# A change to a kernel

A Trainium2 kernel in raw Bass. Each change is traced through the code before it is run; then its result is given, and at the end why.

## The reference

~~~python
import numpy as np
import jax
import jax.numpy as jnp
def _softmax(x, axis=-1):
    return jax.nn.softmax(x, axis=axis)
def _gelu(x):
    return jax.nn.gelu(x, approximate=True)
def _silu(x):
    return jax.nn.silu(x)
def _sigmoid(x):
    return jax.nn.sigmoid(x)
def _layernorm(x, axis=-1, eps=1e-05):
    m = jnp.mean(x, axis=axis, keepdims=True)
    v = jnp.var(x, axis=axis, keepdims=True)
    return (x - m) / jnp.sqrt(v + eps)
def _scatter_add(tgt, idx, src, axis=0):
    return tgt.at[idx].add(src)
def _segment_sum(src, seg, n):
    return jax.ops.segment_sum(src, seg, n)
kernel_name = 'mk_sandwich_d1_jaxref_r8_1efdc5'
def setup_inputs(seed: int=0):
    np.random.seed(seed)
    _w = jnp.asarray
    def _L0_attn_setup():
        import jax, jax.numpy as jnp
        import numpy as np
        K_DIM = 64
        SQRT_K = float(np.sqrt(K_DIM))
        def build_metric(halves, diagonals_nk):
            H, K = diagonals_nk.shape
            iu, ju = np.triu_indices(K, k=1)
            m = jnp.zeros((H, K, K), dtype=halves.dtype).at[:, iu, ju].set(halves)
            m = m + m.transpose(0, 2, 1)
            d = np.arange(K)
            return m.at[:, d, d].set(diagonals_nk)
        key = jax.random.key(seed)
        ks = jax.random.split(key, 6)
        B, W, C, H = (2, 256, 128, 16)
        K = C // H
        return {'in_sequence_bwc': jax.random.normal(ks[0], (B, W, C), dtype=jnp.float32), 'projection_1nck': jax.random.normal(ks[1], (1, H, C, K), dtype=jnp.float32), 'halves': jax.random.normal(ks[2], (H, K * (K + 1) // 2 - K), dtype=jnp.float32), 'diagonals_nk': jax.random.normal(ks[3], (H, K), dtype=jnp.float32), 'mixer_w': jax.random.normal(ks[4], (C, C), dtype=jnp.float32), 'mixer_b': jax.random.normal(ks[5], (C,), dtype=jnp.float32)}
    _L0_attn_in = _L0_attn_setup()
    def _L0_ffn_setup():
        import jax, jax.numpy as jnp
        import numpy as np
        E = 8
        H = 128
        M = 256
        K = 2
        SE = 1
        BSZ, SEQ = (2, 128)
        W_SCALE = 0.02
        key = jax.random.key(seed)
        ks = jax.random.split(key, 9)
        return {'x': jax.random.normal(ks[0], (BSZ, SEQ, H), jnp.float32), 'gate_w': jax.random.normal(ks[1], (E, H), jnp.float32) * W_SCALE, 'beta': jnp.zeros((E,), jnp.float32), 'gate_proj_w': jax.random.normal(ks[2], (E, H, M), jnp.float32) * W_SCALE, 'up_proj_w': jax.random.normal(ks[3], (E, H, M), jnp.float32) * W_SCALE, 'down_proj_w': jax.random.normal(ks[4], (E, M, H), jnp.float32) * W_SCALE, 'shared_gate_w': jax.random.normal(ks[5], (SE, H, M), jnp.float32) * W_SCALE, 'shared_up_w': jax.random.normal(ks[6], (SE, H, M), jnp.float32) * W_SCALE, 'shared_down_w': jax.random.normal(ks[7], (SE, M, H), jnp.float32) * W_SCALE}
    _L0_ffn_in = _L0_ffn_setup()
    _d = {'L0_attn_in_sequence_bwc': _L0_attn_in['in_sequence_bwc'], 'L0_attn_projection_1nck': _L0_attn_in['projection_1nck'], 'L0_attn_halves': _L0_attn_in['halves'], 'L0_attn_diagonals_nk': _L0_attn_in['diagonals_nk'], 'L0_attn_mixer_w': _L0_attn_in['mixer_w'], 'L0_attn_mixer_b': _L0_attn_in['mixer_b'], 'L0_ffn_gate_w': _L0_ffn_in['gate_w'], 'L0_ffn_beta': _L0_ffn_in['beta'], 'L0_ffn_gate_proj_w': _L0_ffn_in['gate_proj_w'], 'L0_ffn_up_proj_w': _L0_ffn_in['up_proj_w'], 'L0_ffn_down_proj_w': _L0_ffn_in['down_proj_w'], 'L0_ffn_shared_gate_w': _L0_ffn_in['shared_gate_w'], 'L0_ffn_shared_up_w': _L0_ffn_in['shared_up_w'], 'L0_ffn_shared_down_w': _L0_ffn_in['shared_down_w']}
    _x0 = _d['L0_attn_in_sequence_bwc']
    _d['L0_attn_in_sequence_bwc'] = jax.random.normal(jax.random.fold_in(jax.random.key(seed), 1), (2, 2048, 128), dtype=_x0.dtype)
    del _x0
    return _d
def reference(L0_attn_in_sequence_bwc, L0_attn_projection_1nck, L0_attn_halves, L0_attn_diagonals_nk, L0_attn_mixer_w, L0_attn_mixer_b, L0_ffn_gate_w, L0_ffn_beta, L0_ffn_gate_proj_w, L0_ffn_up_proj_w, L0_ffn_down_proj_w, L0_ffn_shared_gate_w, L0_ffn_shared_up_w, L0_ffn_shared_down_w):
    def _L0_attn_ref(in_sequence_bwc, projection_1nck, halves, diagonals_nk, mixer_w, mixer_b):
        import jax, jax.numpy as jnp
        import numpy as np
        K_DIM = 64
        SQRT_K = float(np.sqrt(K_DIM))
        def build_metric(halves, diagonals_nk):
            H, K = diagonals_nk.shape
            iu, ju = np.triu_indices(K, k=1)
            m = jnp.zeros((H, K, K), dtype=halves.dtype).at[:, iu, ju].set(halves)
            m = m + m.transpose(0, 2, 1)
            d = np.arange(K)
            return m.at[:, d, d].set(diagonals_nk)
        B, W, C = in_sequence_bwc.shape
        metric_nkk = build_metric(halves, diagonals_nk)
        proj_nck = projection_1nck[0]
        proj_bnwk = jnp.einsum('bwc,nck->bnwk', in_sequence_bwc, proj_nck)
        pm_bnwk = jnp.einsum('bnwk,nkl->bnwl', proj_bnwk, metric_nkk)
        dots_bnww = jnp.einsum('bnwl,bnvl->bnwv', pm_bnwk, proj_bnwk)
        nudged_bnwk = jnp.einsum('bnwv,bnvk->bnwk', dots_bnww, proj_bnwk)
        nudged_bwc = nudged_bnwk.transpose(0, 2, 1, 3).reshape(B, W, C)
        return nudged_bwc @ mixer_w.T + mixer_b
    def _L0_ffn_ref(x, gate_w, beta, gate_proj_w, up_proj_w, down_proj_w, shared_gate_w, shared_up_w, shared_down_w):
        import jax, jax.numpy as jnp
        import numpy as np
        E = 8
        H = 128
        M = 256
        K = 2
        SE = 1
        BSZ, SEQ = (2, 128)
        W_SCALE = 0.02
        B0, S0, H0 = x.shape
        xt = x.reshape(-1, H0)
        B = xt.shape[0]
        logits = xt @ gate_w.T
        _, idx = jax.lax.top_k(logits + beta, K)
        probs = jax.nn.sigmoid(jnp.take_along_axis(logits, idx, axis=-1))
        c = jnp.zeros((B, E), xt.dtype).at[jnp.arange(B)[:, None], idx].add(probs)
        g = jnp.einsum('bh,ehm->bem', xt, gate_proj_w)
        u = jnp.einsum('bh,ehm->bem', xt, up_proj_w)
        h = jax.nn.silu(g) * u
        eo = jnp.einsum('bem,emh->beh', h, down_proj_w)
        combined = jnp.einsum('beh,be->bh', eo, c)
        sg = jnp.einsum('bh,ehm->bem', xt, shared_gate_w)
        su = jnp.einsum('bh,ehm->bem', xt, shared_up_w)
        sh = jax.nn.silu(sg) * su
        shared_out = jnp.einsum('bem,emh->beh', sh, shared_down_w).sum(axis=1)
        return (combined + shared_out).reshape(B0, S0, H0)
    x = L0_attn_in_sequence_bwc
    x = x + _layernorm(_L0_attn_ref(_layernorm(x, axis=-1), L0_attn_projection_1nck, L0_attn_halves, L0_attn_diagonals_nk, L0_attn_mixer_w, L0_attn_mixer_b), axis=-1)
    x = x + _layernorm(_L0_ffn_ref(_layernorm(x, axis=-1), L0_ffn_gate_w, L0_ffn_beta, L0_ffn_gate_proj_w, L0_ffn_up_proj_w, L0_ffn_down_proj_w, L0_ffn_shared_gate_w, L0_ffn_shared_up_w, L0_ffn_shared_down_w), axis=-1)
    return x
_drawn_inputs = setup_inputs
def setup_inputs(seed=0):
    import zlib
    import numpy as np
    out = dict(_drawn_inputs(seed))
    spreads = {'L0_ffn_beta': (0.0, 0.1)}
    factors = {}
    for name, (base, spread) in spreads.items():
        noise = np.random.default_rng([zlib.crc32(name.encode()), seed]).standard_normal(out[name].shape)
        drawn = base * np.exp(spread * noise) if base else spread * noise
        out[name] = jnp.asarray(drawn.astype(out[name].dtype))
    for name, factor in factors.items():
        out[name] = (out[name] * factor).astype(out[name].dtype)
    return out
~~~

## The kernel

This version passes the check below. Parts that the changes do not touch are left out, as marked.

~~~python
from contextlib import ExitStack
import concourse.bass as bass
from concourse import mybir
F32 = mybir.dt.float32
F32R = mybir.dt.float32r
# ... lines 6 to 11 stand in the diff
P = 128
G = 4
EPS = 1e-5
TOPK = 2
def build_sandwich(nc, x, proj, halves, diag, mixer_w, mixer_b, gate_w, beta,
                   wg, wu, wd, sg, su, sd, out):
    B, W, C = x.shape
    H, K = diag.shape
    E, _, M = wg.shape
    MC = M // P
    TPB = W // P
    QS = TPB // G
    STEPS = B * QS
    TILES = B * TPB
    T = B * W
    assert C == P and H * K == P and B == 2 and TOPK * M == 4 * P and STEPS == E
    REGION = T + P
    XN, W0, W1, DEST, ID, PS = 0, P, P + 1, P + 2, P + 3, P + 4
    SENT_ROW = P + 4
    ROW = 2 * P + 4
    ALL_ROWS = E * REGION
    UNROLL = 12
    FIRST = (T + (E - 1) * (P - 1)) // P
    SECOND = FIRST
    SLOTS = FIRST + SECOND
    EARLY = 5
    LATE = FIRST - UNROLL
    assert (EARLY * G * P - E * (P - 1)) // P >= UNROLL
    NOWHERE = ALL_ROWS + P
    SENT = 16 * G
    RING = 24
    GROUPS = -(-SLOTS // UNROLL)
    x_v = x.rearrange("b (p j) c -> p b j c", p=P)
    out_v = out.rearrange("b (p j) c -> p b j c", p=P)
    with ExitStack() as ctx:
        def sb(name, shape, dt=F32):
# ... lines 48 to 55 stand in the diff
        xnT = sb("xnT", [P, B, TPB * P])
        x1 = sb("x1", [P, B, TPB, C])
# ... lines 58 to 61 left out
        down = sb("down", [P, E + 1, MC, C])
        down_nmean = sb("down_nmean", [P, E + 1, MC])
        warm = sb("warm", [P, G * P], BF16)
        ident = sb("ident", [P, P])
# ... lines 66 to 73 left out
        bias_hi = sb("bias_hi", [2, C], F32R)
        bias_2 = sb("bias_2", [2, C], F32R)
# ... lines 76 to 80 left out
        empty_row = sb("empty_row", [P, ROW])
# ... lines 82 to 87 left out
        mix = sb("mix", [P, C])
        mixT = sb("mixT", [P, C])
# ... lines 90 to 97 left out
        gw = sb("gw", [E, C])
# ... lines 99 to 115 left out
        mv3 = [sb(f"mv3_{u}", [P, G, 2]) for u in range(2)]
        src = [sb(f"src{u}", [P, G, SENT_ROW]) for u in range(STEPS)]
        slot = [sb(f"slot{u}", [P, G], U32) for u in range(STEPS)]
        xT = [sb(f"xT{u}", [P, G * P]) for u in range(2)]
        silT = [sb(f"silT{a}", [P, G * P]) for a in range(MC)]
        xn_all = sb("xn_all", [P, 4, G, C])
        xn = [xn_all[:, u] for u in range(4)]
# ... lines 123 to 127 left out
        ix = sb("ix", [P, G, 8], U32)
# ... lines 129 to 143 left out
        step_of = [sb(f"step_of{n}", [1, E]) for n in range(4)]
        upto_e = sb("upto_e", [1, E + 1])
# ... lines 146 to 153 stand in the diff
        row_f = sb("row_f", [1, LATE])
        row_g = sb("row_g", [1, LATE])
        row_i = sb("row_i", [1, SLOTS], I32)
# ... lines 157 to 159 left out
        need_f = sb("need_f", [1, SECOND])
        need_i = sb("need_i", [1, SECOND], I32)
# ... lines 162 to 169 stand in the diff
        hid = [work[:, 2 + v // 2, v % 2, :] for v in range(6)]
        down_junk = work[:, 0, 0, :].rearrange("p (a c) -> p a c", a=MC)
        junk = [work[:, 1 + u].rearrange("p v (i c) -> p (v i) c", c=C) for u in range(2)]
        first_y = X
        bank = [ctx.enter_context(nc.psum_tensor(f"bank{i}", [P, 512], F32)) for i in range(8)]
# ... lines 175 to 185 left out
        xT_ps = ysh_ps = bank[2]
# ... lines 187 to 190 left out
        slot_ps = [bank[n] for n in (1, 3, 4, 5, 6, 7, 0, 2)]
# ... lines 192 to 226 left out
        x1_done = sem("x1_done")
# ... lines 228 to 230 left out
        xt_done = sem("xt_done")
        xT_tr = sem("xT_tr")
# ... lines 233 to 237 left out
        th_done = sem("th_done")
        prob_c = sem("prob_c")
# ... lines 240 to 245 stand in the diff
        hid_done = sem("hid_done")
        ysh_mm = sem("ysh_mm")
        ysh_done = sem("ysh_done")
        down_c = sem("down_c")
        empty_out = sem("empty_out")
        pads_out = sem("pads_out")
        high_pads = sem("high_pads")
# ... lines 253 to 257 left out
        ids_done = sem("ids_done")
        early_tables = sem("early_tables")
# ... lines 260 to 266 stand in the diff
        slot_mm = sem("slot_mm")
# ... lines 268 to 273 left out
        store_out = [sem(f"store_out{v}") for v in range(RING)]
# ... lines 275 to 286 left out
        def after(eng, s, value):
            if not isinstance(value, int) or value > 0:
                eng.wait_ge(s, value)
        def ring(r):
            return r % RING
        def uses(v):
            return len(range(v, SLOTS, RING))
        def group(j):
            return slice(j * UNROLL, min((j + 1) * UNROLL, SLOTS))
        def length(j):
            return min(UNROLL, SLOTS - j * UNROLL)
        def wait_tables(eng, j):
# ... lines 299 to 302 left out
            if (j + 1) * UNROLL > FIRST:
# ... lines 304 to 306 left out
        def tile(t, s, i):
            return t[:, s // QS, s % QS * G + i, :]
# ... lines 309 to 311 left out
        def _(sp):
# ... lines 313 to 325 left out
            sp.dma_start(gu_f[:, 0:E, M:2 * M], wu.rearrange("e h m -> h e m")).then_inc(gu_in, 16)
# ... lines 327 to 342 stand in the diff
            for r in range(UNROLL):
                load(r)
            pad_at = [sp.alloc_register(f"pad_at{e}") for e in range(TOPK * E)]
            sp.wait_ge(pad_ready, 1)
# ... lines 347 to 353 stand in the diff
            sp.wait_ge(pads_out, 16 * (E - 1))
            for r in range(UNROLL, SLOTS):
                if r % UNROLL == 0:
                    if (r // UNROLL + 1) * UNROLL > FIRST:
                        sp.wait_ge(second_tables, 1)
                    sp.reg_load(first_row[0:length(r // UNROLL)], row_i[0:1, group(r // UNROLL)])
                if r == FIRST:
                    sp.wait_ge(high_pads, 16 * (E - 1))
                if r >= FIRST:
                    b = r - FIRST
                    sp.wait_ge(first_landed, sp.value_load(need_i[0:1, b:b + 1], min_val=UNROLL, max_val=FIRST))
                load(r)
# ... lines 366 to 372 stand in the diff
                sp.dma_start(tiles(first_y, s)[:, 0:G // 2], res_v[:, s * G:s * G + G // 2, :]).then_inc(y_in[s], 16)
# ... lines 374 to 378 left out
        def _(gp):
            done = [0]
            def link(ins):
                done[0] += 1
                ins.then_inc(pool_chain, 1)
                gp.wait_ge(pool_chain, done[0])
            nc.gpsimd.memset(mhalf[:], -0.5)
            nc.gpsimd.memset(ucomp[:], 0.0).then_inc(zeroed, 1)
            link(nc.gpsimd.memset(ident[:], 0.0))
            link(nc.gpsimd.affine_select(out=ident[:], in_=ident[:], compare_op=ALU.not_equal, fill=1.0,
                                         base=0, pattern=[[-1, P]], channel_multiplier=1))
            nc.gpsimd.memset(ones_row[:], 1.0)
            nc.gpsimd.tensor_scalar(lower[:], ident[0:2, 0:1], 1.0, None, ALU.subtract)
            nc.gpsimd.tensor_scalar(centre[:], ident[:], 1.0 / P, None, ALU.subtract).then_inc(consts, 1)
# ... lines 393 to 410 left out
            for i in range(STEPS):
                nc.gpsimd.iota(src[i][:, :, ID:ID + 1].rearrange("p i a -> p (i a)").bitcast(I32), pattern=[[1, G]],
                               base=i * G, channel_multiplier=TILES).then_inc(ids_done, 1)
            def ln1(s):
                gp.wait_ge(mv1_done, s + 1)
                nc.gpsimd.tensor_scalar(nmean1[:, s, :], mv1[:, s, :, 0], -1.0, None, ALU.mult)
                gp.wait_ge(vpe1_done, s + 1)
# ... lines 418 to 422 left out
            gp.wait_ge(metric_in, 16 * K)
            nc.gpsimd.tensor_tensor(ubig[:].rearrange("p (h k) -> p h k", h=H),
                                    bc(ucomp[:], 1, [P, H, K]), headmask[:], ALU.mult).then_inc(metric_ready, 1)
            link(nc.gpsimd.tensor_scalar(iddiag[:], ident[:], dcomp[:], None, ALU.mult))
            gp.wait_ge(metric_ready, 1)
# ... lines 428 to 437 left out
            link(nc.gpsimd.memset(empty_row[:], 0.0))
            nc.gpsimd.memset(empty_row[:, DEST:ID + 1].bitcast(I32), NOWHERE).then_inc(route_consts, 1)
            ln1(QS + 1)
            def powers(i, lo=0, hi=2):
                u = i % 2
                if lo == 0:
                    gp.wait_ge(vpe3_done, i + 1)
                    after(gp, xt_done, (i - 1) * G)
                if hi == 2:
                    gp.wait_ge(vpe2_done, i + 2)
                    after(gp, x1_done, i * G)
# ... lines 449 to 451 left out
                else:
# ... lines 453 to 462 stand in the diff
            powers(0, lo=1)
# ... lines 464 to 468 left out
            def landed(r):
                gp.wait_ge(store_out[ring(r)], 16 * (r // RING + 1))
                gp.sem_inc(first_landed, 1)
            for r in range(FIRST):
# ... lines 473 to 479 stand in the diff
            for r in range(FIRST - 3, FIRST):
                landed(r)
            for r in range(FIRST, SLOTS):
                gp.wait_ge(sum2_done, r - FIRST + 1)
                nc.gpsimd.indirect_dma_start(
                    res_d, bass.IndirectOffsetOnAxis(ap=rowt[ring(r)][:, ID:ID + 1].bitcast(U32), axis=0),
                    rowt[ring(r)][:, PS:PS + P], None, bounds_check=T - 1, oob_is_err=False
                ).then_inc(store_out[ring(r)], 16)
            for n, (s, at, count) in enumerate(units[:ROOT]):
                u = n % 2
                after(gp, sum_done, n - 1)
                gp.wait_ge(sumsq4_done, n + 1)
                nc.gpsimd.tensor_scalar(vpe[u][:, 1, 0:count], sumsq[u][:, 0:count], 1.0 / P, EPS, ALU.mult,
                                        ALU.add).then_inc(ln4_c, 1)
                gp.wait_ge(ln4_c, 2 * n + 1)
# ... lines 495 to 497 left out
        def _(act):
# ... lines 499 to 507 left out
            def normalise(s, first, last):
                if first == 0:
                    act.wait_ge(ln1_done, s + 1)
                    after(act, gram_tr, s - 3)
                for i in range(first, last):
                    nc.scalar.activation(xn[s % 4][:, i, :], tile(X, s, i), ACT.Identity, bias=shift1[:, s, i:i + 1],
                                         scale=rstd1[:, s, i:i + 1]).then_inc(xn_done, 1)
            def weight_copy(n, dst, of):
                act.wait_ge(prep_mm, n)
                nc.scalar.activation(dst[:], of, ACT.Copy).then_inc(prep_sb, 1)
            def gram_copy(b):
                act.wait_ge(gram_done, b + 1)
                nc.scalar.activation(S_sb[b][:], S_ps[b], ACT.Copy).then_inc(chain_sb[b], 1)
            def chain_copy(b, n, dst):
                act.wait_ge(chain_mm[b], n)
                nc.scalar.activation(dst[b][:], chain_ps[b], ACT.Copy).then_inc(chain_sb[b], 1)
            def LT_copy():
                act.wait_ge(LT_mm, 1)
                nc.scalar.activation(LT[:], LT_ps, ACT.Copy).then_inc(LT_sb, 1)
            def squares(i):
                act.wait_ge(attn_mm, i + 1)
                after(act, vpe2_done, i - 1)
                for n in range(G):
                    last = nc.scalar.activation(junk[i % 2][:, n, :], attn_ps[i][:, n * P:(n + 1) * P], ACT.Square,
                                                accum_out=sumsq[i % 2][:, n:n + 1])
                last.then_inc(sumsq_done, 1)
            def xT_copy(i):
                act.wait_ge(xT_tr, i + 1)
                after(act, gu_mm, (i - 1) * MC)
                nc.scalar.activation(xT[i % 2][:], xT_ps[:, :], ACT.Copy).then_inc(xT_sb, 1)
            def tanh(i):
                act.wait_ge(lgb_done, i + 1)
                after(act, prob_c, (i - 1) * 2)
                nc.scalar.activation(th[i % 2][:], lg_ps, ACT.Tanh, scale=0.5).then_inc(th_done, 1)
            def silu(i, a):
                act.wait_ge(gu_mm, i * MC + a + 1)
                after(act, hid_done, (i - 1) * MC + a + 1)
                nc.scalar.activation(silT[a][:], gate_ps[a][:, :], ACT.Silu).then_inc(silu_done, 1)
            def ysh_copy(i):
                act.wait_ge(ysh_mm, i + 1)
                nc.scalar.activation(yshT[:, i, :], ysh_ps[:, :], ACT.Copy).then_inc(ysh_done, 1)
            def centre_down(e, n):
                for a in range(MC):
                    last = nc.scalar.activation(down_junk[:, a, :], down[:, e, a, :], ACT.Copy, scale=-1.0 / C,
                                                accum_out=down_nmean[:, e, a:a + 1])
                last.then_inc(down_c, 1)
                act.wait_ge(down_c, 2 * n + 1)
                for a in range(MC):
# ... lines 556 to 565 stand in the diff
                act.reg_load(gate_of[0:length(j)], exp_i[0:1, group(j)])
            def weight_copy_of(r):
                at = 0
                e = act.snap(gate_of[r % UNROLL], min_val=0, max_val=E - 1)
                nc.scalar.activation(wcur[r % COPIES][:, at:at + M],
                                     gu_f[:, bass.ds(e, 1), at:at + M].rearrange("p a m -> p (a m)"),
                                     ACT.Copy).then_inc(act_cur, 1)
            act.wait_ge(consts, 1)
            nc.scalar.activation(ones_r[:], ones_row[:], ACT.Copy)
# ... lines 575 to 585 left out
            squares(0)
            squares(1)
# ... lines 588 to 593 stand in the diff
            act.wait_ge(shared_in, 48)
            centre_down(E, 0)
            gram_copy(1)
            act.wait_ge(down_in, 16 * E)
# ... lines 598 to 603 stand in the diff
                    chain_copy(1, 3, R_sb)
                    chain_copy(1, 4, A_sb)
# ... lines 606 to 609 left out
                    for a in range(MC):
                        silu(i - 2, a)
# ... lines 612 to 617 stand in the diff
                    weight_copy_of(0)
                tanh(i)
# ... lines 620 to 627 left out
            row_copy(0)
            weight_copy_of(3)
            silu(STEPS - 1, 1)
            row_copy(1)
            def routed(r):
                if r < SLOTS:
# ... lines 634 to 641 stand in the diff
                    weight_copy_of(r + AHEAD)
            ysh_copy(DIRECT - 1)
            row_copy(2)
            for r in range(SLOTS):
                routed(r)
            for v in range(RING):
# ... lines 648 to 652 left out
            for n, (s, at, count) in enumerate(units):
                u = n % 2
                act.wait_ge(z_mm, n + 1)
                after(act, ln4_c, min(n - 1, ROOT) * 2)
                if n >= ROOT + 2:
                    act.wait_ge(newton_c, (n - 1 - ROOT) * 4)
                for i in range(count):
                    last = nc.scalar.activation(junk[u][:, i, :], z_ps[n][:, i * P:(i + 1) * P], ACT.Square,
                                                accum_out=sumsq[u][:, i:i + 1])
                last.then_inc(sumsq4_done, 1)
# ... lines 663 to 667 left out
        def _(dve):
            def stats1(s):
# ... lines 670 to 672 left out
                for i in range(G):
                    dve.wait_ge(st1_w, s * G + i + 1)
                    last = nc.vector.bn_aggr(mv1[:, s, i, :], st1[s % 2][:, i, :])
                last.then_inc(mv1_done, 1)
# ... lines 677 to 717 left out
            def residual(i):
                second_power(i)
                for n in range(G):
                    nc.vector.scalar_tensor_tensor(
                        out=tile(x1, i, n), in0=attn_ps[i][:, n * P:(n + 1) * P],
                        scalar=rstd[(i - 1) % 2][:, 1, n:n + 1], in1=tile(X, i, n), op0=ALU.mult, op1=ALU.add
                    ).then_inc(x1_done, 1)
                for n in range(G):
                    dve.wait_ge(x1_done, i * G + n + 1)
                    nc.vector.bn_stats(st3[i % 2][:, n, :], tile(x1, i, n)).then_inc(st3_w, 1)
                for n in range(G):
                    dve.wait_ge(st3_w, i * G + n + 1)
                    last = nc.vector.bn_aggr(mv3[i % 2][:, n, :], st3[i % 2][:, n, :])
                last.then_inc(mv3_done, 1)
                dve.wait_ge(mv3_done, i + 1)
                after(dve, rstd3_done, i - 1)
# ... lines 734 to 741 stand in the diff
                def link(ins, n):
                    ins.then_inc(choose_c, 1)
# ... lines 744 to 747 left out
                for n in range(G):
                    last = nc.vector.max(mx[:, n, :], lgb[:, n, :])
                link(last, 1)
                for n in range(G):
                    last = nc.vector.max_index(ix[:, n, :], mx[:, n, :], lgb[:, n, :])
                link(last, 2)
# ... lines 754 to 757 left out
                after(dve, prefix_mm, i)
# ... lines 759 to 764 left out
            def places(i):
                dve.wait_ge(prefix_mm, i + 1)
                nc.vector.tensor_tensor(place[:], pre_ps[:, 0:G, :], bc(carry[:], 1, [P, G, TOPK * E]),
                                        ALU.add).then_inc(place_c, 1)
                dve.wait_ge(prob_c, i * 2 + 2)
                nc.vector.tensor_scalar(src[i][:, :, W0:W1 + 1], weight[:], 0.5, 0.5, ALU.mult, ALU.add)
                dve.wait_ge(place_c, i * 3 + 1)
                nc.vector.tensor_tensor(picked[:].rearrange("p i k e -> p i (k e)"),
                                        chosen[:].rearrange("p i k e -> p i (k e)"), place[:], ALU.mult).then_inc(place_c, 1)
                dve.wait_ge(place_c, i * 3 + 2)
                with nc.allow_low_precision(reason="whole numbers below 2 ** 24"):
                    nc.vector.tensor_reduce(slot[i][:], picked[:, :, 0, :], axis=AX.X, op=ALU.add)
                    nc.vector.tensor_reduce(src[i][:, :, DEST:DEST + 1].rearrange("p i a -> p (i a)").bitcast(U32),
                                            picked[:, :, 1, :], axis=AX.X, op=ALU.add).then_inc(src_done, 1)
                nc.vector.tensor_tensor(carry[:], carry[:], pre_ps[:, G, :], ALU.add).then_inc(place_c, 1)
                dve.wait_ge(place_c, i * 3 + 3)
# ... lines 781 to 798 left out
            def early_rows():
# ... lines 800 to 805 left out
                nc.vector.tensor_scalar(upto_e[:, 1:E + 1], ends[0][:], float(UNROLL * P), None, ALU.min)
                link(nc.vector.tensor_tensor(early_past[:], bc(iota_r[:, 0:UNROLL], 2, [1, UNROLL, E]),
                                             bc(ends[0][:], 1, [1, UNROLL, E]), ALU.is_ge))
                nc.vector.tensor_tensor(taken[:, 0:E], upto_e[:, 1:E + 1], upto_e[:, 0:E], ALU.subtract)
                link(nc.vector.tensor_tensor(early_past_s[:], early_past[:], bc(step_of[0][:], 1, [1, UNROLL, E]),
# ... lines 811 to 822 left out
            def table_part(n):
# ... lines 824 to 844 left out
                elif n == 7:
                    nc.vector.tensor_reduce(row_f[:], past_s, axis=AX.X, op=ALU.add).then_inc(tab_c, 1)
# ... lines 847 to 852 left out
                elif n == 10:
                    nc.vector.tensor_reduce(exp_f[:], past, axis=AX.X, op=ALU.add).then_inc(tab_c, 1)
# ... lines 855 to 897 left out
            def up_copy(r):
                e = dve.snap(up_of[r % UNROLL], min_val=0, max_val=E - 1)
                nc.vector.tensor_copy(wcur[r % COPIES][:, M:2 * M],
                                      gu_f[:, bass.ds(e, 1), M:2 * M].rearrange("p a m -> p (a m)")).then_inc(dve_cur, 1)
# ... lines 902 to 948 left out
            def first_sum(r):
                row = rowt[ring(r)]
                nc.vector.tensor_scalar(row[:, PS:PS + P], slot_ps[r % 8][:, 0:C], row[:, W0:W0 + 1], None,
                                        ALU.mult).then_inc(first_done, 1)
            def second_sum(r):
                row = rowt[ring(r)]
                nc.vector.scalar_tensor_tensor(out=row[:, PS:PS + P], in0=slot_ps[r % 8][:, 0:C], scalar=row[:, W1:W1 + 1],
                                               in1=row[:, PS:PS + P], op0=ALU.mult, op1=ALU.add).then_inc(sum2_done, 1)
# ... lines 957 to 977 left out
            for n in range(UNITS + 3):
                if n >= 3:
# ... lines 980 to 1002 left out
                    for i in range(count):
                        last = nc.vector.scalar_tensor_tensor(
                            out=tile(first_y, s, at + i), in0=z_ps[m][:, i * P:(i + 1) * P],
                            scalar=rstd[u][:, 1, i:i + 1], in1=tile(x1, s, at + i), op0=ALU.mult, op1=ALU.add)
                    last.then_inc(sum_done, 1)
        @block.tensor
        def _(pe):
# ... lines 1010 to 1014 left out
            def weights():
                pe.wait_ge(attn_w_in, 48)
                nc.tensor.transpose(WT_ps, Wf, ident[:]).then_inc(prep_mm, 1)
                mm(mixT_ps, mix[:], centre[:], start=True, stop=True).then_inc(prep_mm, 1)
                mm(bias_ps, mixb[:].to_broadcast([P, 2]), centre[:], start=True, stop=True).then_inc(prep_mm, 1)
            def router_weights():
                pe.wait_ge(router_w_in, 32)
                nc.tensor.transpose(gwT_ps, gw[:], ident[0:E, 0:E]).then_inc(prep_mm, 1)
            def gram(s):
                b = s // QS
                for i in range(G):
                    pe.wait_ge(xn_done, s * G + i + 1)
                    last = mm(S_ps[b], xn[s % 4][:, i, :], xn[s % 4][:, i, :], start=s % QS == 0 and i == 0,
                              stop=i == G - 1, skip_group_check=True)
                    if s % QS == QS - 1 and i == G - 1:
                        last.then_inc(gram_done, 1)
                    if i == 0:
                        after(pe, xnT_done, s - 1)
                    last = nc.tensor.transpose(xnT_ps[s % 2][:, i * P:(i + 1) * P], xn[s % 4][:, i, :], ident[:])
                last.then_inc(gram_tr, 1)
# ... lines 1035 to 1037 left out
            def metric_T():
                pe.wait_ge(metric_ready, 1)
                nc.tensor.transpose(ubigT_ps, ubig[:], ident[:]).then_inc(ubigT_mm, 1)
# ... lines 1041 to 1044 left out
            def attention(i):
# ... lines 1046 to 1051 left out
                if i >= 2:
                    pe.wait_ge(x1_done, (i - 1) * G)
                mm(attn_ps[i][:, :], ones_r[:], bc(bias_2[:], 1, [2, G, C]), start=True, stop=False,
                   skip_group_check=True)
                for n in range(G):
                    at = (i % QS * G + n) * P
                    last = mm(attn_ps[i][:, n * P:(n + 1) * P], xnT[:, b, at:at + P], A_sb[b][:], start=False, stop=True,
                              skip_group_check=True)
                last.then_inc(attn_mm, 1)
# ... lines 1061 to 1081 left out
            def rows_T(i):
                for n in range(G):
                    pe.wait_ge(xt_done, i * G + n + 1)
# ... lines 1085 to 1091 stand in the diff
                after(pe, place_c, i * 3)
                for n in range(G):
                    last = mm(lg_ps[:, n, :], xT[i % 2][:, n * P:(n + 1) * P], gwT[:], start=True, stop=True)
                last.then_inc(logits_mm, 1)
            def prefix(i):
# ... lines 1097 to 1099 left out
                for n in range(G):
                    last = mm(pre_ps[:, n + 1:G + 1, :], ones_b[:], bc(mask[:, n, :], 1, [P, G - n, TOPK * E]),
                              start=False, stop=n == G - 1)
                last.then_inc(prefix_mm, 1)
            def shared(i, a, part):
# ... lines 1105 to 1110 left out
                if part == 0:
                    after(pe, silu_done, (i - 1) * MC + a + 1)
                else:
                    after(pe, hid_done, (i - 1) * MC + a + 1)
                at = part * M + a * P
                ps = (gate_ps, up_ps)[part][a]
                last = mm(ps[:, :], gu_f[:, E, at:at + P], xT[i % 2][:], start=True, stop=True)
                if part == 1:
                    last.then_inc(gu_mm, 1)
            def shared_down(i):
# ... lines 1121 to 1124 left out
                after(pe, ysh_done, i)
                for a in range(MC):
                    last = mm(ysh_ps[:, :], down[:, E, a, :], hT[i][a], start=a == 0, stop=a == MC - 1)
                last.then_inc(ysh_mm, 1)
# ... lines 1129 to 1135 left out
            for i in range(1, STEPS):
# ... lines 1137 to 1159 left out
                    shared(i - 1, 1, 0)
                prefix(i)
# ... lines 1162 to 1169 stand in the diff
                    pe.wait_ge(ysh_done, DIRECT)
# ... lines 1171 to 1183 stand in the diff
            def expert(r):
                return bass.ds(pe.snap(experts[r // UNROLL % 2][r % UNROLL], min_val=0, max_val=E - 1), 1)
            def load_experts(j):
                wait_tables(pe, j)
                pe.reg_load(experts[j % 2][0:length(j)], exp_i[0:1, group(j)])
# ... lines 1189 to 1194 stand in the diff
                    for n in range(2 * MC):
                        last = mm(slot_ps[r % 8][:, n * P:(n + 1) * P], wcur[r % COPIES][:, n * P:(n + 1) * P],
                                  xTr[r % 6][:], start=True, stop=True)
# ... lines 1198 to 1205 stand in the diff
                    pe.wait_ge(slot_hid, n + 1)
                    for a in range(MC):
                        last = mm(slot_ps[n % 8][:, 0:C], hid[n % 6][:, a * P:(a + 1) * P], down[:, e, a, :], start=a == 0,
                                  stop=a == MC - 1)
                    last.then_inc(y_mm, 1)
# ... lines 1211 to 1217 stand in the diff
            pe.wait_ge(slot_hid, SLOTS)
            pe.wait_ge(sum2_done, SECOND)
            def add(n, of, start, stop):
                s, at, count = units[n]
                return mm(z_ps[n][:, 0:count * P], ident[:],
                          tiles(of, s)[:, at:at + count].rearrange("p i c -> p (i c)"), start=start, stop=stop,
                          skip_group_check=True)
            def add_shared(n):
                s, at, count = units[n]
                for i in range(at, at + count):
                    part = z_ps[n][:, (i - at) * P:(i - at + 1) * P]
                    if s < DIRECT:
                        mm(part, yshT[:, s, i * P:(i + 1) * P], ident[:], start=i == at, stop=False,
# ... lines 1231 to 1247 left out
def kernel(**inputs):
# ... lines 1249 to 1253 left out
    for name in _INS:
        a = np.ascontiguousarray(inputs[name])
        arrays[f"in_{name}"] = a
        args.append(nc.dram_tensor(f"in_{name}", a.shape, mybir.dt.from_np(a.dtype), kind="ExternalInput").ap())
    shape = inputs[_INS[0]].shape
    args.append(nc.dram_tensor("out_0", shape, F32, kind="ExternalOutput").ap())
# ... lines 1260 to 1262 left out
~~~

## The check

Each version is built for the chip and then run in the instruction-level simulator with its race detector on. The run must end, and the outputs must be finite and agree with the reference within bounds. A version can fail by a data race, a semaphore race, a deadlock, NaN or inf, wrong values, a read of memory that it has not written, or a refusal by the build. The simulator fills memory that was never written with NaN and refuses most reads of bytes that still belong to an earlier tile.

## Change 1, to the kernel above

~~~diff
--- before.py
+++ after.py
@@ -6,6 +6,7 @@
 BF16 = mybir.dt.bfloat16
 I32 = mybir.dt.int32
 U32 = mybir.dt.uint32
+U16 = mybir.dt.uint16
 ALU = mybir.AluOpType
 ACT = mybir.ActivationFunctionType
 AX = mybir.AxisListType
@@ -48,8 +49,8 @@
             return ctx.enter_context(nc.sbuf_tensor(name, shape, dt))
         def sem(name):
             return ctx.enter_context(nc.semaphore(name))
-        low_d = nc.dram_tensor("lower_rows", [ALL_ROWS + P, SENT_ROW], F32).ap()
-        high_d = nc.dram_tensor("higher_rows", [ALL_ROWS + P, ROW], F32).ap()
+        low_d = nc.dram_tensor("lower_rows", [ALL_ROWS + P, SENT_ROW], U32).ap()
+        high_d = nc.dram_tensor("higher_rows", [ALL_ROWS + P, ROW], U32).ap()
         res_d = nc.dram_tensor("token_results", [T, C], F32).ap()
         res_v = res_d.rearrange("(p t) c -> p t c", p=P)
         X = sb("X", [P, B, TPB, C])
@@ -146,8 +147,8 @@
         taken = sb("taken", [1, E + 1])
         early_past, early_past_s = (sb(f"early_past{n}", [1, UNROLL, E]) for n in range(2))
         early_row = sb("early_row", [1, UNROLL])
-        past, past_s = (xn_all[0:1, 2 * n:2 * n + 2].rearrange("p u i c -> p (u i c)")[:, 0:LATE * E]
-                        .rearrange("p (s e) -> p s e", e=E) for n in range(2))
+        past_t, past_st = (sb(f"past{n}", [1, LATE, E]) for n in range(2))
+        past, past_s = past_t[:], past_st[:]
         past2, past2_s, past2_n = (sb(f"past2_{n}", [1, SECOND, E]) for n in range(3))
         exp_f = sb("exp_f", [1, LATE])
         exp_i = sb("exp_i", [1, SLOTS], I32)
@@ -162,8 +163,13 @@
         rowt = [sb(f"rowt{v}", [P, ROW]) for v in range(RING)]
         COPIES = 6
         AHEAD = 4
+        TURN = 3
         BEHIND = 3
         wcur = [sb(f"wcur{v}", [P, 2 * M]) for v in range(COPIES)]
+        fresh = [wcur[4 + u][:].rearrange("p (i c) -> p i c", c=C) for u in range(2)]
+        TURNED = 16
+        planes = [xn_all[:].rearrange("p u i c -> p (u i) c")[:, v].bitcast(U16).rearrange("p (h t) -> p h t", h=2)
+                  for v in range(TURNED)]
         xTr = [sb(f"xTr{v}", [P, P]) for v in range(6)]
         work = sb("work", [P, 5, 2, M])
         sgate = [work[:, v // 2, v % 2, :] for v in range(4)]
@@ -240,6 +246,7 @@
         prefix_mm = sem("prefix_mm")
         place_c = sem("place_c")
         src_done = sem("src_done")
+        planes_done = sem("planes_done")
         rows_out = [sem(f"rows_out_{n}") for n in ("early", "late")]
         gu_mm = sem("gu_mm")
         silu_done = sem("silu_done")
@@ -260,7 +267,6 @@
         tab2_c = sem("tab2_c")
         second_tables = sem("second_tables")
         row_in = [sem(f"row_in{v}") for v in range(RING)]
-        rowT_tr = sem("rowT_tr")
         xTr_done = sem("xTr_done")
         act_cur = sem("act_cur")
         dve_cur = sem("dve_cur")
@@ -327,16 +333,20 @@
             for e in range(E):
                 sp.dma_start(down[:, e, :, :], wd[e].rearrange("(a p) h -> p a h", p=P)).then_inc(down_in, 16)
             sp.wait_ge(route_consts, 1)
-            sp.dma_start(low_d[ALL_ROWS:ALL_ROWS + P, :], empty_row[:, 0:SENT_ROW]).then_inc(empty_out, 16)
-            sp.dma_start(high_d[ALL_ROWS:ALL_ROWS + P, :], empty_row[:]).then_inc(empty_out, 16)
+            sp.dma_start(low_d[ALL_ROWS:ALL_ROWS + P, :], empty_row[:, 0:SENT_ROW].bitcast(U32)).then_inc(empty_out, 16)
+            sp.dma_start(high_d[ALL_ROWS:ALL_ROWS + P, :], empty_row[:].bitcast(U32)).then_inc(empty_out, 16)
             first_row = [sp.alloc_register(f"first_row{v}") for v in range(UNROLL)]
             def load(r):
+                table = low_d if r < FIRST else high_d
+                after(sp, xTr_done, r + 1 - TURNED)
                 after(sp, store_out[ring(r)], r // RING * 16)
                 row = sp.snap(first_row[r % UNROLL], min_val=0, max_val=ALL_ROWS)
+                sp.dma_start_transpose(planes[r % TURNED], table[bass.ds(row, P), XN:XN + P].bitcast(U16)
+                                       ).then_inc(row_in[ring(r)], 16)
                 if r < FIRST:
-                    sp.dma_start(rowt[ring(r)][:, 0:SENT_ROW], low_d[bass.ds(row, P), :]).then_inc(row_in[ring(r)], 16)
+                    sp.dma_start(rowt[ring(r)][:, 0:SENT_ROW].bitcast(U32), low_d[bass.ds(row, P), :]).then_inc(row_in[ring(r)], 16)
                 else:
-                    sp.dma_start(rowt[ring(r)][:, :], high_d[bass.ds(row, P), :]).then_inc(row_in[ring(r)], 16)
+                    sp.dma_start(rowt[ring(r)][:, P:ROW].bitcast(U32), high_d[bass.ds(row, P), P:ROW]).then_inc(row_in[ring(r)], 16)
             sp.wait_ge(early_tables, 1)
             sp.wait_ge(rows_out[0], SENT * EARLY)
             sp.reg_load(first_row[0:UNROLL], row_i[0:1, group(0)])
@@ -347,7 +357,7 @@
             sp.reg_load(pad_at, pad_row[0:1, 0:TOPK * E])
             for e in range(E - 1):
                 row = sp.snap(pad_at[e], min_val=0, max_val=ALL_ROWS)
-                sp.dma_start(low_d[bass.ds(row, P), :], empty_row[:, 0:SENT_ROW]).then_inc(pads_out, 16)
+                sp.dma_start(low_d[bass.ds(row, P), :], empty_row[:, 0:SENT_ROW].bitcast(U32)).then_inc(pads_out, 16)
             sp.wait_ge(row_table, 1)
             sp.wait_ge(rows_out[1], SENT * (STEPS - EARLY))
             sp.wait_ge(empty_out, 32)
@@ -366,7 +376,7 @@
                 if RING <= r < RING + E - 1:
                     e = E + 1 + r - RING
                     row = sp.snap(pad_at[e], min_val=0, max_val=ALL_ROWS)
-                    sp.dma_start(high_d[bass.ds(row, P), :], empty_row[:]).then_inc(high_pads, 16)
+                    sp.dma_start(high_d[bass.ds(row, P), :], empty_row[:].bitcast(U32)).then_inc(high_pads, 16)
             for v in range(RING):
                 sp.wait_ge(store_out[v], 16 * uses(v))
             for s in range(STEPS):
@@ -453,10 +463,11 @@
                     ins.then_inc(rstd2_done, 1)
             def scatter(i):
                 gp.wait_ge(src_done, i + 1)
+                gp.wait_ge(planes_done, i + 1)
                 for n in range(G):
                     nc.gpsimd.indirect_dma_start(
                         low_d, bass.IndirectOffsetOnAxis(ap=slot[i][:, n:n + 1], axis=0),
-                        src[i][:, n, :], None).then_inc(rows_out[i >= EARLY], 16)
+                        src[i][:, n, :].bitcast(U32), None).then_inc(rows_out[i >= EARLY], 16)
             powers(-1, lo=1)
             ln1(QS + 2)
             powers(0, hi=1)
@@ -473,7 +484,7 @@
                 gp.wait_ge(first_done, r + 1)
                 nc.gpsimd.indirect_dma_start(
                     high_d, bass.IndirectOffsetOnAxis(ap=rowt[ring(r)][:, DEST:DEST + 1].bitcast(U32), axis=0),
-                    rowt[ring(r)][:, :], None, bounds_check=ALL_ROWS - 1, oob_is_err=False
+                    rowt[ring(r)][:, :].bitcast(U32), None, bounds_check=ALL_ROWS - 1, oob_is_err=False
                 ).then_inc(store_out[ring(r)], 16)
                 if r >= 3:
                     landed(r - 3)
@@ -556,10 +567,16 @@
                     last = nc.scalar.activation(down[:, e, a, :], down[:, e, a, :], ACT.Identity,
                                                 bias=down_nmean[:, e, a:a + 1])
                 last.then_inc(down_c, 1)
+            def halves_apart(i):
+                act.wait_ge(xt_done, (i + 1) * G)
+                nc.scalar.activation(src[i][:, :, XN:XN + P].bitcast(U16).rearrange("p i (h c) -> p i h c", h=2),
+                                     fresh[i % 2].bitcast(U16).rearrange("p i (c h) -> p i h c", h=2),
+                                     ACT.Copy).then_inc(planes_done, 1)
             def row_copy(r):
-                act.wait_ge(rowT_tr, r + 1)
+                act.wait_ge(row_in[ring(r)], r // RING * 32 + 32)
                 after(act, slot_mm, r - 5)
-                nc.scalar.activation(xTr[r % 6][:], slot_ps[r % 8][:, 0:P], ACT.Copy).then_inc(xTr_done, 1)
+                nc.scalar.activation(xTr[r % 6][:].bitcast(U16).rearrange("p (t h) -> p t h", h=2),
+                                     planes[r % TURNED].rearrange("p h t -> p t h"), ACT.Copy).then_inc(xTr_done, 1)
             gate_of = [act.alloc_register(f"gate_of{v}") for v in range(UNROLL)]
             def gate_experts(j):
                 wait_tables(act, j)
@@ -588,6 +605,7 @@
             normalise(5, 0, G)
             squares(2)
             xT_copy(0)
+            halves_apart(0)
             tanh(0)
             normalise(6, 0, G)
             normalise(7, 0, G)
@@ -598,6 +616,7 @@
             for i in range(1, STEPS):
                 if i == 1:
                     xT_copy(1)
+                    halves_apart(1)
                     chain_copy(1, 1, T1)
                     squares(3)
                     tanh(1)
@@ -612,6 +631,7 @@
                 if i + 2 < STEPS:
                     squares(i + 2)
                 xT_copy(i)
+                halves_apart(i)
                 if i == STEPS - 1:
                     act.wait_ge(gu_in, 32)
                     gate_experts(0)
@@ -634,8 +654,8 @@
                     act.wait_ge(slot_mm, r + 1)
                     after(act, slot_hid, r - 3)
                     nc.scalar.activation(sgate[r % 4], slot_ps[r % 8][:, 0:M], ACT.Silu).then_inc(slot_silu, 1)
-                if r + BEHIND < SLOTS:
-                    row_copy(r + BEHIND)
+                if r + TURN < SLOTS:
+                    row_copy(r + TURN)
                 if r + AHEAD < SLOTS:
                     if (r + AHEAD) % UNROLL == 0:
                         gate_experts((r + AHEAD) // UNROLL)
@@ -734,8 +754,10 @@
                 nc.vector.tensor_scalar(vpe[i % 2][:, 0, :], mv3[i % 2][:, :, 1], EPS, None, ALU.add).then_inc(vpe3_done, 1)
             def normalise(i):
                 dve.wait_ge(rstd3_done, i + 1)
+                after(dve, xT_tr, i - 1)
+                after(dve, planes_done, i - 1)
                 for n in range(G):
-                    nc.vector.tensor_scalar(src[i][:, n, XN:XN + P], tile(x1, i, n), mv3[i % 2][:, n, 0:1],
+                    nc.vector.tensor_scalar(fresh[i % 2][:, n, :], tile(x1, i, n), mv3[i % 2][:, n, 0:1],
                                             rstd[i % 2][:, 0, n:n + 1], ALU.subtract, ALU.mult).then_inc(xt_done, 1)
             def choose(i):
                 CH = 4
@@ -1085,7 +1107,7 @@
                     if n == 0:
                         after(pe, xT_sb, i)
                         after(pe, ysh_done, i - 3)
-                    last = nc.tensor.transpose(xT_ps[:, n * P:(n + 1) * P], src[i][:, n, XN:XN + P], ident[:])
+                    last = nc.tensor.transpose(xT_ps[:, n * P:(n + 1) * P], fresh[i % 2][:, n, :], ident[:])
                 last.then_inc(xT_tr, 1)
             def logits(i):
                 pe.wait_ge(xT_sb, i + 1)
@@ -1162,8 +1184,11 @@
                 if i != 2:
                     shared(i - 1, 1, 0)
                 shared(i - 1, 1, 1)
-            def row_T(r):
-                pe.wait_ge(row_in[ring(r)], r // RING * 16 + 16)
+            def free_bank(r):
+                if r == 0:
+                    pe.wait_ge(x1_done, STEPS * G)
+                if r == 1:
+                    pe.wait_ge(place_c, STEPS * 3)
                 if r == 2:
                     pe.wait_ge(hid_done, STEPS * MC)
                 if r == 7:
@@ -1171,13 +1196,8 @@
                 if r >= 8:
                     after(pe, first_done, min(r - 7, FIRST))
                     after(pe, sum2_done, r - 7 - FIRST)
-                nc.tensor.transpose(slot_ps[r % 8][:, 0:P], rowt[ring(r)][:, XN:XN + P], ident[:]).then_inc(rowT_tr, 1)
             shared(STEPS - 1, 0, 0)
             shared(STEPS - 1, 0, 1)
-            pe.wait_ge(x1_done, STEPS * G)
-            row_T(0)
-            pe.wait_ge(place_c, STEPS * 3)
-            row_T(1)
             shared(STEPS - 1, 1, 0)
             shared(STEPS - 1, 1, 1)
             experts = [[pe.alloc_register(f"expert{k}_{v}") for v in range(UNROLL)] for k in range(2)]
@@ -1189,6 +1209,7 @@
             def routed(r):
                 v = r % UNROLL
                 if r < SLOTS:
+                    free_bank(r)
                     pe.wait_ge(xTr_done, r + 1)
                     pe.wait_ge(act_cur, r + 1)
                     pe.wait_ge(dve_cur, r + 1)
@@ -1198,8 +1219,6 @@
                     last.then_inc(slot_mm, 1)
                 if v == 10 and r // UNROLL + 1 < GROUPS:
                     load_experts(r // UNROLL + 1)
-                if r + BEHIND < SLOTS:
-                    row_T(r + BEHIND)
                 if r >= BEHIND:
                     n = r - BEHIND
                     e = expert(n)
@@ -1211,7 +1230,6 @@
             shared_down(DIRECT - 1)
             load_experts(0)
             pe.wait_ge(down_c, 2 * (E + 1))
-            row_T(2)
             for r in range(SLOTS + BEHIND):
                 routed(r)
             pe.wait_ge(ysh_done, DIRECT)
~~~

### Trace

1. The hunks, in order.
   - `U16` is added. `low_d` and `high_d` become U32.
   - `past`/`past_s` leave `xn_all` for two [1, 26, 8] tensors.
   - `TURN = 3` is added. `fresh` is a view of `wcur[4]`/`wcur[5]`. `planes[0..15]` are U16 views of `xn_all`.
   - Semaphore `planes_done` is added and `rowT_tr` removed.
   - `load` gains a transposing DMA, a wait on `xTr_done`, and a P:ROW load for the high table. Pads are bitcast.
   - `scatter` waits `planes_done`. The indirect sources are bitcast.
   - ACT gains `halves_apart(i)`, and `row_copy` reads `planes`.
   - DVE `normalise` writes `fresh` after two new waits. PE `rows_T` reads `fresh`.
   - PE `row_T` becomes `free_bank`, called inside `routed(r)`.

2. Constants: T=4096, FIRST=(4096+889)//128=38, SLOTS=76, LATE=26, RING=24, STEPS=8, SENT_ROW=132, ROW=260. The two `past` tensors take 832 bytes each. The total cannot be formed from the printed lines, and the growth is small.

3. Does the data layout round-trip? `fresh` viewed as U16 is (c h). `halves_apart` writes (h c), so a row's first 128 halfwords are the low halves and the next 128 the high halves. The DMA transposes [128 rows, 256] so that column h*128+c becomes partition c, plane h, and `planes[v]` is [P, 2, 128]. `row_copy` reads `p t h` and writes `(t h)` into `xTr`, which gives xTr[c, t] = x[t, c]. ACT computes in fp32, and a U16 value up to 65535 is exact there. The bits agree.

4. Is the transpose legal? SP is a HWDGE queue, the dtype is 2 bytes, 128 rows is a multiple of 16, and the destination is SBUF. DMA Transpose in the Trainium skill also asks for 32-byte alignment. Plane v starts 512*v bytes into `xn_all`, so only the base of `xn_all` counts, and the allocator's rule is not printed. The source start sits in a register at a 528-byte pitch; the Trainium skill does not forbid that. Whether the builder takes a [128, 2, 128] output for a [128, 256] input is likewise not shown. This remains the open build risk.

5. The skill warns about two transposing streams in flight together. Every transpose here is issued from SP, and the GpSimd indirect DMAs carry no transpose. One stream exists.

6. `row_in[ring(r)]` now receives 16+16 per use. `row_copy(0)` waits 32, `row_copy(23)` waits 32, and `row_copy(24)` waits 64. Could a partial count of both DMAs pass? Only the full 32 passes, so both have landed. For r=24, SP first waits `store_out[0]` >= 16, which lies downstream of `row_copy(0)`, so no increment of the second use meets the first wait.

7. Reuse of `planes`: `load(16)` writes plane 0 after `xTr_done` >= 1, which is `row_copy(0)` complete. `load(75)` waits 60, so row 59 (75-16) has been copied. Loads 0..15 have no such wait, so their earlier owner is `xn`. The first load waits `rows_out[0]` for five steps. Step 4 belongs to batch 1 and needs `A_sb[1]`, which is computed after `gram_done` 2. The last `xn` transpose of s=7 is issued directly after that matmul and before the chain matmuls on PE, and matmuls complete in order. The old owner is finished. `past` no longer shares these bytes. Other aliases on left-out lines are not visible.

8. `fresh`: `normalise(2)` waits `xT_tr` >= 1 and `planes_done` >= 1, the two readers of step 0. `normalise(7)` waits 6 and 6, the readers of step 5. ACT issues `halves_apart` for step 0 before the loop, step 1 in the `i == 1` branch, and 2..7 later. The branch separation lies on lines 606 to 609; `xT_copy` has the same pairing, so the count is 8. No cycle appears, since `halves_apart(i)` needs only `normalise(i)`.

9. Can weights overwrite `fresh`? ACT issues weight copies 0..3 before `routed`, and `weight_copy_of(4)` in `routed(0)`, after `halves_apart(7)` and after `xT_copy(7)`, which saw `xT_tr` 8. On DVE, `up_copy(4)` and `up_copy(5)` write the upper halves, and their place is on left-out lines. If they follow `places(7)`, its `prob_c` value descends from `tanh(7)`. ACT issues that after `halves_apart(7)`, and ACT is strict FIFO, so the reads are over. If they were issued earlier they could race. `AHEAD = 4` on ACT suggests that 4 and 5 are not fetched early, but this stays unseen.

10. `src`: each step has its own tile. ACT writes XN:XN+P, DVE the weights and destination, and Pool the ids. `scatter(i)` waits `src_done` and `planes_done` at i+1. The logits and shared experts read `xT`, made from `fresh`, so no printed reader still expects plain fp32 in `src`.

11. High rows: `first_sum` fills PS, and the whole `rowt` row, split halves included, is scattered to `high_d`. For r >= 38 the load covers P:ROW, which holds W0, W1, DEST, ID and PS. `second_sum` and the result scatter read only those. The split x comes from the transpose of `high_d`, issued after the `need_i` wait. Pad rows hold zeros in XN:XN+P, transposed to zeros.

12. Removed PE waits: `row_T` was the only reader waiting on `row_in`. Now ACT waits on it before `xTr_done`, PE waits for `xTr_done`, and `first_sum` follows PE, so its read of W0 is ordered. `rowT_tr` has no printed use left.

13. Banks: `routed(0)` writes bank 1 after `x1_done` 32, `routed(1)` bank 3 after `place_c` 24, `routed(2)` bank 4 after `hid_done`, and `routed(7)` bank 2 after `ysh_done`. `routed(8)` reuses bank 1 after `first_done` 1, and `routed(46)` waits `first_done` 38 and `sum2_done` 1. Does `routed(0)` now outrun `hid_done`? It does, but it touches only bank 1, which the old `row_T(0)` also required quiet. ACT reads such as `tanh(7)` precede `row_copy(0)`, hence `xTr_done`. The waits still cover each bank.

14. Deadlock: `load(38)` needs `first_landed`, and PE reaches the wait for `xTr_done` 39 in `routed(38)`, after down products 0..34. The old code put `row_T(38)` in `routed(35)`, before product 32, so PE's demand has become looser. ACT still copies row r+3 in `routed(r)`. The extra SP wait for row r-16 concerns a row long since loaded: `load(28)` needs `row_copy(12)`, whose load precedes it. No circle closes.

15. Weighing: no printed line gives a certain fault. The riskiest new access is the transposing write into `planes`, closed by `after(sp, xTr_done, r + 1 - TURNED)` and, for the first round, by the `rows_out[0]` wait. What remains is a build refusal over the transpose's shape or alignment, then a race of `up_copy` with `fresh`. The forecast is a pass.

Verdict before the run: it passes the check (chance of passing: 77 in 100).

### Result

The version passed the check. It also gave the right result on a Trainium2 chip.

## Why change 1 passed

A near version produced NaN or inf:

~~~text
NonfiniteError: src0 has 37 nan elements, 0.2189867424242424%
~~~

From that version to this one (the hunks that bear on the fault; 4 others are left out):

~~~diff
--- before.py
+++ after.py
@@ -50,6 +50,6 @@
         def sem(name):
             return ctx.enter_context(nc.semaphore(name))
-        low_d = nc.dram_tensor("lower_rows", [ALL_ROWS + P, SENT_ROW], F32).ap()
-        high_d = nc.dram_tensor("higher_rows", [ALL_ROWS + P, ROW], F32).ap()
+        low_d = nc.dram_tensor("lower_rows", [ALL_ROWS + P, SENT_ROW], U32).ap()
+        high_d = nc.dram_tensor("higher_rows", [ALL_ROWS + P, ROW], U32).ap()
         res_d = nc.dram_tensor("token_results", [T, C], F32).ap()
         res_v = res_d.rearrange("(p t) c -> p t c", p=P)
@@ -468,5 +468,5 @@
                     nc.gpsimd.indirect_dma_start(
                         low_d, bass.IndirectOffsetOnAxis(ap=slot[i][:, n:n + 1], axis=0),
-                        src[i][:, n, :], None).then_inc(rows_out[i >= EARLY], 16)
+                        src[i][:, n, :].bitcast(U32), None).then_inc(rows_out[i >= EARLY], 16)
             powers(-1, lo=1)
             ln1(QS + 2)
~~~

The risk lies in the representation. `halves_apart` writes `src[i]`'s XN columns through `.bitcast(U16)` as 128 low halves, then 128 high halves. Each aligned four bytes there joins halves of two different floats, so read as F32 a word of two low halves is an arbitrary pattern, and some patterns are NaN though every x is finite.

The line that keeps it right is `src[i][:, n, :].bitcast(U32), None` with `low_d` declared U32: the scatter moves words that have no NaN. The same holds for the row loads and for the scatter of `rowt[ring(r)][:, :].bitcast(U32)` into `high_d`.

The near version scattered `src[i][:, n, :]` as F32. Its message names `src0`: 37 NaN elements, 0.21898…%. That is 37 of 16896, and 128 × 132 = 16896 is one `src[0][:, n, :]` slice, the source of one indirect DMA. The rule comes from the message: the simulator's finiteness test refused F32 data that are really packed halves. Four other hunks between the two versions are not printed; the message names only `src0`, which the printed scatter hunk reads. Raw copies would move the same bytes, so likely only the checker objects.

The trace in hindsight. The forecast was right, but no step asked what the packed halves look like as F32, which is what the U32 changes guard. Step 1 only lists "The indirect sources are bitcast"; step 3 proves the bits return, not that the DMAs between may carry them. Step 15 names the transposing write into `planes` as riskiest; the near run shows the scatter's dtype was the tighter place.

Step 14's "after down products 0..34" is true: `routed(38)` waits before its own down product 35, and 0..34 are issued by then. Step 4 is incomplete: the 528-byte pitch is that of `low_d` only, while the transposes from `high_d` start at a pitch of 260 × 4 = 1040 bytes.

The result settles step 4's doubts about shape and alignment, and step 9's about `up_copy`, which rested on left-out lines, as did parts of steps 7 and 8.

To carry over. When a change stores rearranged 16-bit halves in an F32 buffer, check that every DMA carrying those bytes views source and destination as integers, since the simulator's finiteness test reads them by dtype.
